# A change to a kernel

A Trainium2 kernel in raw Bass. Each change is traced through the code before it is run; then its result is given, and at the end why.

## The inputs

From the reference program:

~~~python
kernel_name = 'mk_early_fusion_d2_tok_img768_r4_3024fa'
~~~

The reference program's inputs, by name, type and shape:

~~~text
x: float32 [16, 3, 128, 128]
txt: float32 [16, 32, 192]
L0_tok_ln_weight: float32 [3840]
L0_tok_ln_bias: float32 [3840]
L0_tok_proj_weight: float32 [192, 3840]
L0_tok_proj_bias: float32 [192]
L0_attn_W_reduce: float32 [192, 96]
L0_attn_b_reduce: float32 [96]
L0_attn_W_qkv: float32 [96, 288]
L0_attn_b_qkv: float32 [288]
L0_attn_W_proj: float32 [96, 192]
L0_attn_b_proj: float32 [192]
L0_ffn_w_router: float32 [192, 8]
L0_ffn_wi: float32 [8, 192, 768]
L0_ffn_wo: float32 [8, 768, 192]
L1_attn_w_qkv: float32 [576, 192]
L1_attn_w_proj: float32 [192, 192]
L1_attn_b_proj: float32 [192]
L1_ffn_slot_params: float32 [192, 8, 4]
L1_ffn_scale: float32 []
L1_ffn_W_down: float32 [8, 192, 24]
L1_ffn_b_down: float32 [8, 24]
L1_ffn_W_up: float32 [8, 24, 192]
L1_ffn_b_up: float32 [8, 192]
~~~

## The kernel

This version passes the check below. Parts that the changes do not touch are left out, as marked.

~~~python
from contextlib import ExitStack
import concourse.bass as bass
from concourse import mybir
ALU = mybir.AluOpType
ACT = mybir.ActivationFunctionType
F32 = mybir.dt.float32
AX_X = mybir.AxisListType.X
AX_XY = mybir.AxisListType.XY
B, C, IMG, PATCH = 16, 3, 128, 16
SIDE = IMG // PATCH
IMG_TOK = SIDE * SIDE
TXT_TOK = 32
# ... lines 13 to 23 left out
J, NB, QB = 4, 3, 32
TOK = NB * 128
TILES = J * NB
# ... lines 27 to 32 left out
S = 2 * N
# ... lines 34 to 68 left out
def build(nc, xin, xhalo, txt, wtok, wtok2, lnw, lnb, tokbias, consts, wred, bred, wqkv0, bqkv0, wproj0, bproj0,
          wrouter, wi, wo, wq1, wkv1, wproj1, bproj1, slots, lscale, wdown, bdown, wup, bup, out):
    with ExitStack() as ctx:
        def sb(name, shape, dt=F32):
            return ctx.enter_context(nc.sbuf_tensor("sb_" + name, shape, dt))
        sems = {}
        def sem(name):
            if name not in sems:
                sems[name] = ctx.enter_context(nc.semaphore(name))
            return sems[name]
        def need(eng, name, count):
            if count > 0:
                eng.wait_ge(sem(name), count)
# ... lines 82 to 88 left out
        h = sb("h", [128, J, NB, D])
# ... lines 90 to 92 left out
        p_var = sb("p_var", [128, 8 + 3 * NB * J + 2 * PS_])
# ... lines 94 to 115 left out
        stat6 = sb("stat6", [128, NB, 6])
        mv_a = sb("mv_a", [128, J, NB, 2])
        rs_a = sb("rs_a", [128, J, NB])
        sd_a = sb("sd_a", [128, J, NB])
        mv_r = sb("mv_r", [128, J, NB, 2])
        dm_r = sb("dm_r", [128, NB])
        rs_r = sb("rs_r", [128, J, NB])
        xn = sb("xn", [128, NB, D])
        xnT = sb("xnT", [HD, 2, TOK])
        xrT = sb("xrT", [C1 + 1, TOK + 8])
        qT = sb("qT", [C1, TOK + 8])
        smax = sb("smax", [128, NGRP, 4 * GRP])
        ssum = sb("ssum", [128, NGRP, 4 * GRP])
        oT = sb("oT", [WP, 3, TOK])
        mid = sb("attn0_hidT_attn1", [128, 9216])
        k_exp = mid[0:C1, 0:1536].rearrange("c (r t) -> c r t", r=GRP)
        v_exp = mid[:, 1536:4608].rearrange("k (q b s c) -> k q b s c", q=2, b=4, s=SEGS)
        prob = mid[:, 4608:7680].rearrange("t (q g b r k) -> t q g b r k", q=2, g=NGRP, b=4, r=GRP)
        probT = mid[:, 7680:9216].rearrange("k (g b t) -> k g b t", g=NGRP, b=4)
        w_router = sb("w_router", [HD, 2, E])
        xn2 = sb("xn2", [128, J, NB, D])
        logits = sb("logits", [128, J + 1, NB, E])
        choice = sb("choice", [128, J, 5, 2 * E])
        r_exp = sb("r_exp", [128, TILES, E])
        r_sums = sb("r_sums", [128, 2, TILES])
        r_sum = sb("r_first_sum", [128, J, E])
        r_top = sb("r_top", [128, 3, NB])
        r_e = sb("r_e", [128, 2, NB, E])
        slot_of = sb("slot_of", [128, TILES, E])
        gate_of = sb("gate_of", [128, TILES, E])
        turn_space = sb("onehot_combT", [128, TILES * E // 2 * 128])
        onehot = turn_space[:, 0:2 * NB * E * CAP].rearrange("t (q b s) -> t q b s", q=2, b=NB)
        x_sq = turn_space[:, 0:4 * nx].rearrange("k (q t n) -> k q t n", q=4, t=KT)
        x_ss = turn_space[:, 4 * nx:4 * nx + 512].rearrange("k (q n) -> k q n", q=2)
        w_pT = turn_space[0:HD, 5 * nx:5 * nx + 2 * WP].rearrange("k (a c) -> k a c", a=2)
        combT = turn_space[:].rearrange("s (i e t) -> s i e t", i=TILES, e=E // 2)
        comb = sb("comb", [128, 2, E, PADCAP])
        ne = E * PAIRS * CAP
        xeT = x_space[:, 0:2 * ne].rearrange("k (a e g c) -> k a e g c", a=2, e=E, g=PAIRS)
        wi_sl = sb("wi_sl", [128, NW, WI_COLS])
        wo_sl = sb("wo_sl", [128, NW, FT, D])
        hidT = mid[:, 0:2 * FT * SLOTS].rearrange("f (q t s) -> f q t s", q=2, t=FT)
        e_out = w_space[:].rearrange("s (g e) d -> s g e d", g=PAIRS)
        w_q1 = sb("w_q1", [HD, 2, D])
        w_kv1 = sb("w_kv1", [HD, 2, 2 * D])
        w_proj1 = sb("w_proj1", [HD + 1, 2, D])
        kv1 = mid[:, 0:1152].rearrange("t (b n) -> t b n", b=NB)
        abs_k = mid[:, 1152:1152 + D]
        q1T = mid[0:HD, 1728:2496].rearrange("k (a t) -> k a t", a=2)
        kv_bd = mid[0:HD, 2496:3264].rearrange("k (b a n) -> k b a n", b=4, a=2)
        o1T = mid[0:HD + 1, 3264:4032].rearrange("k (a t) -> k a t", a=2)
        den = sb("den", [HD, 6, 8])
        mv_b = sb("mv_b", [128, NB, 2])
        rs_b = sb("rs_b", [128, NB])
        slot_raw = sb("slot_raw", [HD, 2, NP])
        slot_sq = sb("slot_sq", [HD, 2, NP])
        slot_n = sb("slot_n", [HD, 2, NP])
        slot_s = sb("slot_s", [HD, 6, 2 * PS_])
        l_scale = sb("l_scale", [HD, 1])
        w_down = sb("w_down", [HD, 2, D])
        b_down = sb("b_down", [HD, 2])
        w_up = sb("w_up", [HD, 2, D])
        b_up = sb("b_up", [128, D])
        mv_s = sb("mv_s", [128, NB, 2])
        soft_st = sb("soft_stat", [128, 10, NB])
        xs = mid[:, 4032:4608].rearrange("t (b d) -> t b d", b=NB)
        xsT = mid[0:HD, 4608:5376].rearrange("k (a t) -> k a t", a=2)
        dspT = mid[:, 5376:5472]
        dsp = mid[:, 5472:5568].rearrange("t (b s) -> t b s", b=NB)
        dsp_bd = mid[:, 5568:5952].rearrange("t (b q s) -> t b q s", b=NB, q=4)
        cmb = mid[:, 5952:6048].rearrange("t (b s) -> t b s", b=NB)
        cmbT = mid[:, 6048:6144].rearrange("s (b t) -> s b t", b=NB)
        y_t = mid[:, 6144:6912].rearrange("s (j d) -> s j d", j=J)
        x_tT = x_space[0:HD, 0:1024].rearrange("k (a s) -> k a s", a=2)
        hidS = x_space[0:HD, 1024:2048].rearrange("k (a s) -> k a s", a=2)
        cmb_bd = x_space[:, 2048:2048 + TILES * 128].rearrange("s (j b q t) -> s j b q t", j=J, b=NB, q=4)
        c_st = sb("c_st", [128, 3, NB])
        d_st = sb("d_st", [128, 3])
        def flip(dst, src):
            rows = src.shape[0]
            return nc.tensor.transpose(dst, src, ident[0:rows, 0:rows])
        def flat(x):
            return x.rearrange("p (b t) -> p b t", b=4)
        def comb_bank(j, part):
            return ((3, 2) if j == 0 else (5, 6))[part]
        def store(eng, j, b):
            eng.dma_start(out[4 * j + b].rearrange("(k t) d -> t k d", k=NB), h[QB * b:QB * b + QB, j]
                          ).then_inc(sem("stored"), 16)
        block = ctx.enter_context(nc.Block())
        @block.sync
        def _(sp):
            def load_images(n):
                q = n % NX
                if n >= NX:
                    sp.wait_ge(sem("tok_ps"), (n - NX) // 2 + 1)
                sp.dma_start(x_k[:, q, 0:KT - 1], xin[n]).then_inc(sem(f"x_in{q}"), 16)
                sp.dma_start(x_k[0:HALO2, q, KT - 1], xhalo[n]).then_inc(sem(f"x_in{q}"), 16)
            def load_expert(e):
# ... lines 214 to 239 left out
            sp.dma_start(h[:, :, 2], txt.rearrange("(j b) t d -> (b t) j d", j=J)).then_inc(sem("txt_in"), 16)
# ... lines 241 to 243 left out
            for dst, src in [(w_red[:, :, 0:C1], wred), (w_red[:, :, C1:], wrouter), (b_red[:], bred), (w_qkv0[0:C1], wqkv0),
# ... lines 245 to 247 left out
                sp.dma_start(dst, src).then_inc(sem("attn0_in"), 16)
# ... lines 249 to 253 left out
            for dst, src in [(w_q1[:], wq1), (w_kv1[:], wkv1), (w_proj1[0:HD], wproj1),
# ... lines 255 to 257 left out
                sp.dma_start(dst, src).then_inc(sem("layer1_in"), 16)
# ... lines 259 to 262 left out
            for j in range(J):
# ... lines 264 to 268 left out
        def _(gp):
            def add_power(dst, var, rows, width, eps, n):
                own = p_var[0:rows, at[0]:at[0] + width]
                at[0] += width
                gp.tensor_scalar(own, var, eps, None, ALU.add).then_inc(sem("p_var"), 1)
                gp.wait_ge(sem("p_var"), n)
                return gp.tensor_tensor(dst, own, half[0:rows, 0:width], ALU.pow)
            at = [0]
            sets = [0]
            def then(ins):
                sets[0] += 1
                ins.then_inc(sem("setup"), 1)
                gp.wait_ge(sem("setup"), sets[0])
            then(gp.memset(prob[:], 0.0))
            then(gp.memset(half[:], -0.5))
            then(gp.memset(sel[:], 0.0))
            for c in range(4):
                then(gp.memset(sel[32 * c:32 * c + 1], 1.0))
            then(gp.memset(x_k[HALO2:128, :, KT - 1], 0.0))
            gp.sem_inc(sem("x_pad"), 1)
            then(gp.memset(xrT[:], 0.0))
            then(gp.memset(qT[:], 0.0))
            then(gp.memset(qmask[:], 0.0))
            then(gp.memset(masks[:], 0.0))
            then(gp.memset(xrT[C1:C1 + 1], 1.0))
            then(gp.memset(oT[C1:WP], 1.0))
            then(gp.memset(comb[:], 0.0))
            then(gp.memset(w_space[:, W_TILES:], 0.0))
            for b in range(4):
                then(gp.memset(qmask[QB * b:QB * b + QB, b:b + 1], 1.0))
            for a in (0, 64):
                then(gp.memset(masks[a:a + QB, 1, a:a + 64], 1.0))
                then(gp.memset(masks[a + QB:a + 64, 1, a + QB:a + 64], 1.0))
                then(gp.memset(masks[a:a + QB, 2, a + QB:a + 64], 1.0))
                then(gp.memset(masks[a:a + 64, 3, a:a + 64], 1.0))
            gp.wait_ge(sem("cst_in"), 16)
            gp.tensor_copy(w_eff[:, :, D], const("mult")).then_inc(sem("mult_ready"), 1)
            for a in (0, 64):
                then(gp.tensor_copy(masks[a:a + 64, 0, a:a + 64], const("tri", 64)[:, 0:64]))
            gp.sem_inc(sem("pads_zero"), 1)
            calls = [0]
            def token_scale(n):
                calls[0] += 1
                gp.wait_ge(sem("tok_var"), n + 1)
                add_power(tok_stat[:, n % 2, 4:5], tok_stat[:, n % 2, 3:4], 128, 1, LN_EPS, calls[0]
                          ).then_inc(sem("tok_rs"), 1)
            def norm_scale(name, j, dst, mv):
# ... lines 316 to 337 stand in the diff
            gp.wait_ge(sem("eo_ps"), 2 * E)
            gp.memset(o1T[HD:HD + 1, 0], 1.0).then_inc(sem("pads_zero"), 1)
            gp.wait_ge(sem("pads_zero"), 2)
            def soft_scale(j):
                gp.wait_ge(sem("s_var"), 2 * j + 2)
# ... lines 343 to 349 stand in the diff
        def _(pe):
            def free(**counts):
                for name, count in counts.items():
                    pe.wait_ge(sem(name), count)
            def patch_tile(j, blk, t):
                bank, at = TOK_AT[j][blk]
                rows = 128 if t < KT - 1 else HALO2
                for b in range(4):
                    cols = slice(IMG_TOK * (b % 2) + QB * blk, IMG_TOK * (b % 2) + QB * blk + QB)
                    nc.tensor.matmul(PS[QB * b:QB * b + QB, bank, at:at + D + 1], x_k[0:rows, (2 * j + b // 2) % NX, t, cols],
                                     w_eff[0:rows, t], start=(t == 0), stop=(t == KT - 1))
            def weight_sums():
                pe.wait_ge(sem("lnwb_in"), 32)
                for t in range(KT):
                    for k in range(5 * t, min(5 * t + 5, W_TILES)):
                        if k in W_CHUNKS:
                            pe.wait_ge(sem(f"wtok_in{W_CHUNKS.index(k)}"), 16)
                        if k < WIDE_TILES:
                            nc.tensor.matmul(PS[:, 0, 0:D], ln_b[:, k:k + 1].to_broadcast([128, 128]), w_tok[:, k],
                                             start=(k == 0), stop=False)
                        else:
                            m = k - WIDE_TILES
                            c = m % 4 * 32
                            nc.tensor.matmul(PS[c:c + 32, 2, 0:D], ln_b[:, k:k + 1].to_broadcast([128, 32]), w_tok[:, k],
                                             start=(m < 4), stop=(m > W_TILES - WIDE_TILES - 4))
                    if t == KT - 1:
                        pe.wait_ge(sem("wtok2_in"), 16)
                        nc.tensor.matmul(PS[0:32, 2, 0:D], ln_b[0:HALO2, W_TILES:W_TILES + 1].to_broadcast([HALO2, 32]),
                                         w_tok2[:], start=False, stop=True)
                    if t == 0:
                        pe.wait_ge(sem("cst_in"), 16)
                    pe.wait_ge(sem("w_eff"), t + 1)
                    rows, c = (128 if t < KT - 1 else HALO2), t % 4 * 32
                    mm = nc.tensor.matmul(PS[c:c + 32, 1, 0:D], ones[0:rows, 0:32], w_eff[0:rows, t, 0:D],
                                          start=(t < 4), stop=(t >= 4))
                    if t == KT - 1:
                        mm.then_inc(sem("sums_ps"), 1)
                    if t == 3:
                        pe.wait_ge(sem("x_in0"), 32)
                        pe.wait_ge(sem("x_in1"), 32)
                        pe.wait_ge(sem("mult_ready"), 1)
                    for u in FIRST_TILES.get(t, ()):
# ... lines 392 to 433 left out
            def turn_inputs(j):
                if j == 0:
                    pe.wait_ge(sem("bias_row"), 2)
                for blk in range(NB):
                    pe.wait_ge(sem("a_xn"), NB * j + blk + 1)
                    for kh in range(2):
                        dst = flat(PS[0:HD, kh, 0:TOK])[:, :, blk * QB:(blk + 1) * QB]
                        mm = flip(dst, xn[:, blk, kh * HD:(kh + 1) * HD])
                mm.then_inc(sem("a_xnT_ps"), 1)
# ... lines 443 to 501 left out
            def count_choices(j):
                pe.wait_ge(sem("r_choice"), 2 * j + 2)
                dst = PS[:, 4, TOK:TOK + NB * 2 * E].rearrange("t (b e) -> t b e", b=NB)
                nc.tensor.matmul(dst, masks[:, 0], choice[:, j, 0:5:2], start=True, stop=False, skip_group_check=True)
                nc.tensor.matmul(dst[:, 1:3], masks[:, 1], choice[:, j, 0:2], start=False, stop=False, skip_group_check=True)
                nc.tensor.matmul(dst[:, 0:2], masks[:, 2], choice[:, j, 3:5], start=False, stop=False, skip_group_check=True)
                nc.tensor.matmul(dst[:, :, E:], masks[:, 3], r_sum[:, j].unsqueeze(1).to_broadcast([128, NB, E]),
                                 start=False, stop=True, skip_group_check=True).then_inc(sem("r_count_ps"), 1)
            def dispatch(j):
                use = DISP_USE[j]
                banks = DISP_BANKS[use % 3]
                for blk in range(NB):
                    pe.wait_ge(sem("r_xn"), NB * j + blk + 1)
                    pe.wait_ge(sem("onehot"), NB * j + blk + 1)
                    for hf in range(2):
                        rows = slice(64 * hf, 64 * hf + 64)
                        mm = nc.tensor.matmul(PS[:, banks[hf], 0:E * CAP], xn2[rows, j, blk, 0:128], onehot[rows, j % 2, blk],
                                              start=(blk == 0), stop=(blk == NB - 1), skip_group_check=True)
                mm.then_inc(sem("disp_ps"), 1)
            def dispatch_tails(p):
                use = TAIL_USE[p]
                banks = DISP_BANKS[use % 3]
                for blk in range(NB):
                    for z in range(2):
                        if blk == 0:
                            pe.wait_ge(sem("r_xn"), NB * (2 * p + z) + NB)
                            pe.wait_ge(sem("onehot"), NB * (2 * p + z) + NB)
                        for hf in range(2):
                            rows = slice(64 * hf, 64 * hf + 64)
                            mm = nc.tensor.matmul(PS[z * DT:(z + 1) * DT, banks[hf], 0:E * CAP], xn2[rows, 2 * p + z, blk, 128:D],
# ... lines 532 to 591 left out
            def turn_linear(j):
                need(pe, "b_q1T", j)
                for blk in range(NB):
                    pe.wait_ge(sem("b_xn"), NB * j + blk + 1)
                    for kh in range(2):
                        mm = flip(PS[0:HD, kh, blk * 128:(blk + 1) * 128], xn[:, blk, kh * HD:(kh + 1) * HD])
                mm.then_inc(sem("b_xnT_ps"), 1)
# ... lines 599 to 642 left out
            def linear_outputs(j):
# ... lines 644 to 647 left out
                for mh in range(2):
                    for b in range(4):
                        dst = PS[0:HD, 1 + mh, 0:TOK].rearrange("k (x b t) -> k b x t", x=NB, b=4)[:, b]
                        src = q1T[:, mh].rearrange("k (x b t) -> k b x t", x=NB, b=4)[:, b]
                        mm = nc.tensor.matmul(dst, kv_bd[:, b, mh], src, start=True, stop=True)
# ... lines 653 to 666 left out
            def turn_soft(j):
                pe.wait_ge(sem("moe_h"), 2 * J)
# ... lines 669 to 695 left out
            def soft_hidden(a, b):
                pe.wait_ge(sem("s_xtT"), b)
                if a == 0:
                    pe.wait_ge(sem("b_q1T"), J)
                    pe.wait_ge(sem("b_o1T"), J)
# ... lines 701 to 707 left out
            def slot_outputs(j):
                pe.wait_ge(sem("s_hidm"), 4 if j == J - 1 else 2)
                if j == 0:
                    pe.wait_ge(sem("b_h"), 2 * J)
                if j == 1:
                    pe.wait_ge(sem("s_xtT"), J)
# ... lines 714 to 718 left out
            def token_outputs(j):
                pe.wait_ge(sem("s_yt"), j + 1)
                pe.wait_ge(sem("s_cmbbd"), j + 1)
                if j == 0:
                    pe.wait_ge(sem("s_lgT"), J)
                    pe.wait_ge(sem("s_dexp"), J)
# ... lines 725 to 962 left out
        def _(act):
# ... lines 964 to 980 left out
            def keep_inputs(j):
                act.wait_ge(sem("a_xnT_ps"), j + 1)
# ... lines 983 to 998 left out
            def keep_keys(j):
# ... lines 1000 to 1002 left out
                for r in range(GRP):
                    nc.scalar.activation(k_exp[:, r], PS[0:C1, 0, 0:TOK], ACT.Copy, scale=hm[:, r:r + 1]
# ... lines 1005 to 1011 left out
            def exp_scores(j, g):
                act.wait_ge(sem("a_sub"), NGRP * j + g + 1)
                pr = prob[:, j % 2, g].rearrange("t b r k -> t (b r) k")[:, :, 0:SEG]
                nc.scalar.activation(pr, pr, ACT.Exp, scale=SCALE0).then_inc(sem("a_exp"), 1)
# ... lines 1016 to 1051 left out
            def keep_linear_inputs(j):
                act.wait_ge(sem("b_xnT_ps"), j + 1)
# ... lines 1054 to 1232 left out
            for j in range(J):
# ... lines 1234 to 1237 left out
        def _(ve):
            def fold_weights():
# ... lines 1240 to 1243 left out
                for t in range(KT - 1):
                    shifts = range(5 * t, 5 * t + 5) if t < KT_IN else range(5 * t, 5 * t + 1)
                    for k in shifts:
                        if k > 0 and k in W_CHUNKS:
                            ve.wait_ge(sem(f"wtok_in{W_CHUNKS.index(k)}"), 16)
                        dst = w_eff[:, t, 0:D]
                        if k == shifts[0]:
                            ins = ve.tensor_scalar(dst, w_tok[:, k], ln_w[:, k:k + 1], None, ALU.mult)
                        else:
                            ve.wait_ge(sem("fold"), n)
                            ins = ve.scalar_tensor_tensor(dst, w_tok[:, k], ln_w[:, k:k + 1], dst, ALU.mult, ALU.add)
# ... lines 1255 to 1260 left out
                ve.tensor_scalar(w_eff[0:HALO2, KT - 1, 0:D], w_tok2[:], ln_w[0:HALO2, W_TILES:W_TILES + 1], None,
                                 ALU.mult).then_inc(sem("w_eff"), 1)
            def keep_sums():
                ve.wait_ge(sem("spread_ps"), 1)
                ve.wait_ge(sem("tokbias_in"), 16)
                ve.tensor_tensor(bias_row[:], PS[:, 0, 0:D], tok_bias[:], ALU.add).then_inc(sem("bias_row"), 1)
                ve.tensor_copy(col_sum[:], PS[:, 0, D:2 * D]).then_inc(sem("bias_row"), 1)
                ve.wait_ge(sem("bias_row"), 2)
            def token_rows(n):
                bank, at = TOK_AT[n // 2][n % 2]
                ps, st = PS[:, bank, at:at + D + 1], tok_stat[:, n % 2]
                sq = PS[:, bank, SQ_AT + n % 2:SQ_AT + n % 2 + 1]
                ve.wait_ge(sem("tok_ps"), n // 2 + 1)
                ve.tensor_scalar(st[:, 0:1], ps[:, D:D + 1], -1.0 / PATCH_DIM, None, ALU.mult).then_inc(sem("tok_m"), 1)
                ve.wait_ge(sem("tok_m"), 2 * n + 1)
                ve.tensor_tensor(st[:, 2:3], st[:, 0:1], st[:, 0:1], ALU.mult).then_inc(sem("tok_m"), 1)
                ve.scalar_tensor_tensor(tok_mid[:, n % 2], col_sum[:], st[:, 0:1], ps[:, 0:D], ALU.mult, ALU.add
                                        ).then_inc(sem("tok_mid"), 1)
                ve.wait_ge(sem("tok_m"), 2 * n + 2)
                ve.scalar_tensor_tensor(st[:, 3:4], sq, 1.0 / PATCH_DIM, st[:, 2:3], ALU.mult, ALU.subtract
                                        ).then_inc(sem("tok_var"), 1)
            def token_write(n):
                ve.wait_ge(sem("tok_rs"), n + 1)
                ve.wait_ge(sem("tok_mid"), n + 1)
                ve.scalar_tensor_tensor(h[:, n // 2, n % 2], tok_mid[:, n % 2], tok_stat[:, n % 2, 4:5], bias_row[:],
                                        ALU.mult, ALU.add).then_inc(sem("h_tok"), 1)
            stats = [0]
            def moments(name, j, mv):
                for blk in range(NB):
                    ve.bn_stats(stat6[:, blk], h[:, j, blk]).then_inc(sem("stat6"), 1)
                for blk in range(NB):
                    stats[0] += 1
                    ve.wait_ge(sem("stat6"), stats[0])
                    ve.bn_aggr(mv[:, blk], stat6[:, blk]).then_inc(sem(name + "_mv"), 1)
            def normalize(name, j, dst, mv, scale):
                for blk in range(NB):
                    ve.tensor_scalar(dst[:, blk], h[:, j, blk], mv[:, blk, 0:1], scale[:, blk:blk + 1], ALU.subtract, ALU.mult
                                     ).then_inc(sem(name), 1)
            def first_moments(j):
                ve.wait_ge(sem("h_tok"), 2 * j + 2)
                if j == 0:
                    ve.wait_ge(sem("txt_in"), 16)
# ... lines 1303 to 1310 stand in the diff
                ve.tensor_copy(w_px[:, D:D + E], PS[0:WP, 7, 2 * WP:2 * WP + E]).then_inc(sem("w_px"), 1)
                ve.tensor_copy(w_px[C1:C1 + E, D + E:PX], ident[C1:C1 + E, C1:C1 + E]).then_inc(sem("w_px"), 1)
                ve.tensor_copy(col_router[:], PS[:, 7, 2 * WP + E:2 * WP + 2 * E]).then_inc(sem("col_router"), 1)
                ve.wait_ge(sem("col_router"), 1)
            def head_values():
                ve.wait_ge(sem("attn0_in"), 16 * ATTN0_DMAS)
                ve.tensor_tensor(w_v4[:].rearrange("c r (g k) -> c r g k", g=NGRP),
                                 w_qkv0[:, 2 * C1:3 * C1].rearrange("c (g k) -> c g k", g=NGRP).unsqueeze(1)
                                 .to_broadcast([C1 + 1, GRP, NGRP, 32]),
                                 v_mask[:].unsqueeze(2).to_broadcast([C1 + 1, GRP, NGRP, 32]), ALU.mult).then_inc(sem("w_v4"), 1)
            every_key = [128, 4 * GRP, SEG]
            def score_view(g):
                return PS[:, 5 + g, 0:TOK].rearrange("t (h k) -> t h k", k=SEG)
            def prob_view(j, g):
                return prob[:, j % 2, g].rearrange("t b r k -> t (b r) k")[:, :, 0:SEG]
            def score_max(j, g):
                n = NGRP * j + g
                ve.wait_ge(sem("a_s_ps"), j + 1)
                ve.tensor_reduce(smax[:, g], score_view(g), AX_X, ALU.max).then_inc(sem("a_max"), 1)
                ve.wait_ge(sem("a_max"), n + 1)
                need(ve, "a_probT_ps", n + 1 - 2 * NGRP)
                if n == 0:
                    ve.wait_ge(sem("pads_zero"), 1)
                ve.tensor_tensor(prob_view(j, g), score_view(g), smax[:, g].unsqueeze(2).to_broadcast(every_key), ALU.subtract
                                 ).then_inc(sem("a_sub"), 1)
            def score_norm(j, g):
                n = NGRP * j + g
                ve.wait_ge(sem("a_exp"), n + 1)
                ve.tensor_reduce(ssum[:, g], prob_view(j, g), AX_X, ALU.add).then_inc(sem("a_sum"), 1)
                ve.wait_ge(sem("a_sum"), 2 * n + 1)
                ve.reciprocal(ssum[:, g], ssum[:, g]).then_inc(sem("a_sum"), 1)
                ve.wait_ge(sem("a_sum"), 2 * n + 2)
                ve.tensor_tensor(prob_view(j, g), prob_view(j, g), ssum[:, g].unsqueeze(2).to_broadcast(every_key), ALU.mult
                                 ).then_inc(sem("a_prob"), 1)
            steps = [0]
            def then(ins):
                steps[0] += 1
                ins.then_inc(sem("r_step"), 1)
                ve.wait_ge(sem("r_step"), steps[0])
            def wide(x, n=NB):
                return x.unsqueeze(2).to_broadcast([128, n, E])
            def add_attention(j):
                ve.wait_ge(sem("a_proj_ps"), j + 1)
                px = PS[:, 2:4].rearrange("t a c -> t (a c)").rearrange("t (b c) -> t b c", c=256)[:, 0:NB]
                ve.tensor_tensor(h[:, j], h[:, j], px[:, :, 0:D], ALU.add).then_inc(sem("a_h"), 1)
                ve.wait_ge(sem("a_sd"), j + 1)
                then(ve.tensor_tensor(logits[:, j], px[:, :, D + E:PX], wide(sd_a[:, j]), ALU.mult))
                ve.tensor_tensor(logits[:, j], logits[:, j], px[:, :, D:D + E], ALU.add).then_inc(sem("r_part"), 1)
            def route_moments(j):
                ve.wait_ge(sem("a_h"), j + 1)
                moments("r", j, mv_r[:, j])
            def route_logits(j):
                ve.wait_ge(sem("r_mv"), NB * j + NB)
                then(ve.tensor_tensor(dm_r[:], mv_a[:, j, :, 0], mv_r[:, j, :, 0], ALU.subtract))
# ... lines 1365 to 1373 stand in the diff
                return choice[:, j, 0:5:2, E:]
            def choose_first(j):
                lg = logits[:, J]
                ve.wait_ge(sem("r_logit"), j + 1)
                then(ve.tensor_reduce(r_top[:, 0], lg, AX_X, ALU.max))
                then(ve.tensor_tensor(r_exp[:, NB * j:NB * j + NB], lg, wide(r_top[:, 0]), ALU.subtract))
            def scale_routes(j):
                own = r_exp[:, NB * j:NB * j + NB]
                ve.wait_ge(sem("r_rs"), j + 1)
                ve.tensor_tensor(own, own, wide(rs_r[:, j]), ALU.mult).then_inc(sem("r_shift"), 1)
            def choose(j):
                lg = logits[:, J]
                rev = const("rev").unsqueeze(1).to_broadcast([128, NB, E])
                def pick(src, best, dst):
                    then(ve.tensor_tensor(r_e[:, 0], src, wide(best), ALU.is_equal))
                    then(ve.tensor_tensor(r_e[:, 0], r_e[:, 0], rev, ALU.mult))
                    then(ve.tensor_reduce(r_top[:, 1], r_e[:, 0], AX_X, ALU.max))
                    then(ve.tensor_tensor(dst, r_e[:, 0], wide(r_top[:, 1]), ALU.is_equal))
                pick(lg, r_top[:, 0], first_of(j))
                then(ve.scalar_tensor_tensor(r_e[:, 1], first_of(j), -3e38, lg, ALU.mult, ALU.add))
                ve.tensor_reduce(r_sum[:, j], first_of(j).rearrange("t b e -> t e b"), AX_X, ALU.add).then_inc(sem("r_choice"), 1)
                then(ve.tensor_reduce(r_top[:, 2], r_e[:, 1], AX_X, ALU.max))
                pick(r_e[:, 1], r_top[:, 2], second_of(j))
                ve.tensor_tensor(choice[:, j, 1:4:2], choice[:, j, 0:3:2], choice[:, j, 2:5:2], ALU.add).then_inc(sem("r_choice"), 1)
            def place(j):
                a = NB * j
                ve.wait_ge(sem("r_count_ps"), j + 1)
                count = PS[:, 4, TOK:TOK + NB * 2 * E].rearrange("t (b e) -> t b e", b=NB)
                then(ve.tensor_tensor(r_e[:, 0], first_of(j), count[:, :, 0:E], ALU.mult))
                ve.tensor_tensor(r_e[:, 1], second_of(j), count[:, :, E:], ALU.mult).then_inc(sem("r_counted"), 1)
                ve.wait_ge(sem("r_counted"), j + 1)
                then(ve.scalar_tensor_tensor(slot_of[:, a:a + NB], r_e[:, 0], -1.0, r_e[:, 1], ALU.add, ALU.add))
            def gates():
                ve.wait_ge(sem("r_exp"), J)
                then(ve.tensor_reduce(r_sums[:, 0], r_exp[:], AX_X, ALU.add))
                then(ve.reciprocal(r_sums[:, 1], r_sums[:, 0]))
                then(ve.tensor_tensor(r_exp[:], r_exp[:], wide(r_sums[:, 1], TILES), ALU.mult))
                for j in range(J):
                    then(ve.tensor_tensor(gate_of[:, NB * j:NB * j + NB], first_of(j), second_of(j), ALU.add))
                then(ve.tensor_tensor(gate_of[:], gate_of[:], r_exp[:], ALU.mult))
            iota = const("iota").unsqueeze(1).to_broadcast([128, E, CAP])
            def slots_of(i):
# ... lines 1416 to 1433 left out
                                 slot_sq[:].rearrange("k a (n s) -> k a s n", n=NS), AX_X, ALU.add).then_inc(sem("slot_step"), 1)
                ve.wait_ge(sem("slot_step"), 2)
                ve.tensor_scalar(slot_s[:, 0], slot_s[:, 3], TINY, None, ALU.max).then_inc(sem("slot_ss"), 1)
                ve.wait_ge(sem("slot_rs"), 1)
                ve.tensor_tensor(slot_s[:, 5], slot_s[:, 3], slot_s[:, 4], ALU.mult).then_inc(sem("slot_step"), 1)
                ve.wait_ge(sem("slot_step"), 3)
                ve.tensor_scalar(slot_s[:, 1], slot_s[:, 5], L2_EPS, None, ALU.add).then_inc(sem("slot_step"), 1)
                ve.wait_ge(sem("slot_step"), 4)
                ve.reciprocal(slot_s[:, 2], slot_s[:, 1]).then_inc(sem("slot_step"), 1)
                ve.wait_ge(sem("slot_step"), 5)
                ve.tensor_scalar(slot_s[:, 5], slot_s[:, 2], l_scale[:], None, ALU.mult).then_inc(sem("slot_step"), 1)
                ve.wait_ge(sem("slot_step"), 6)
                for a in range(2):
                    ve.tensor_tensor(slot_n[:, a].rearrange("k (n s) -> k n s", n=NS),
                                     slot_raw[:, a].rearrange("k (n s) -> k n s", n=NS),
                                     slot_s[:, 5, a * PS_:(a + 1) * PS_].unsqueeze(1).to_broadcast([HD, NS, PS_]), ALU.mult
                                     ).then_inc(sem("slot_n"), 1)
            def build_comb(i):
                need(ve, "combT_ps", i - 1)
                if i == 0:
                    ve.wait_ge(sem("pads_zero"), 1)
                cm = comb[:, i % 2, :, 0:CAP]
                ve.tensor_tensor(cm, iota, slots_of(i), ALU.is_equal).then_inc(sem("comb_hot"), 1)
                ve.wait_ge(sem("comb_hot"), i + 1)
                ve.tensor_tensor(cm, cm, gate_of[:, i].unsqueeze(2).to_broadcast([128, E, CAP]), ALU.mult).then_inc(sem("comb"), 1)
            def keep_expert(e):
                if e == 0:
                    ve.wait_ge(sem("pads_zero"), 1)
                for hf in range(2):
                    ve.wait_ge(sem("eo_ps"), 2 * e + hf + 1)
                    for z in range(2):
                        ve.tensor_copy(e_out[64 * (e % 2):64 * (e % 2) + CAP, hf * 4 + z:hf * 4 + z + 3:2, e // 2],
                                       PS[64 * z:64 * z + CAP, 4 + hf, 0:2 * D].rearrange("s (g d) -> s g d", g=2)
                                       ).then_inc(sem("e_out"), 1)
            def add_experts(j, part):
                ve.wait_ge(sem("moe_ps"), 2 * j + part + 1)
                if part == 0:
                    ve.tensor_tensor(h[:, j, 0:2], h[:, j, 0:2],
                                     PS[:, comb_bank(j, 0), 0:2 * D].rearrange("t (b d) -> t b d", b=2), ALU.add
                                     ).then_inc(sem("moe_h"), 1)
                else:
                    ve.tensor_tensor(h[:, j, 2], h[:, j, 2], PS[:, comb_bank(j, 1), 0:D], ALU.add).then_inc(sem("moe_h"), 1)
# ... lines 1476 to 1485 stand in the diff
                ve.tensor_reduce(abs_k, kv1[:, :, 0:D].rearrange("t b n -> t n b"), AX_X, ALU.add,
                                 apply_absolute_value=True).then_inc(sem("b_absk"), 1)
            def query_norms(j):
                ve.wait_ge(sem("b_q1T"), j + 1)
                for mh in range(2):
                    ve.tensor_reduce(den[:, 0, 4 * mh:4 * mh + 4], q1T[:, mh].rearrange("k (x b t) -> k b x t", x=NB, b=4),
                                     AX_XY, ALU.add, apply_absolute_value=True).then_inc(sem("b_den"), 1)
                ve.wait_ge(sem("b_den"), 5 * j + 2)
                ve.tensor_scalar(den[:, 1], den[:, 0], L1_EPS, None, ALU.max).then_inc(sem("b_den"), 1)
            def norm_products(j):
                ve.wait_ge(sem("b_ka_ps"), j + 1)
                ve.tensor_scalar(den[:, 2], PS[0:HD, 6, 300:308], L1_EPS, None, ALU.max).then_inc(sem("b_knorm"), 1)
                ve.wait_ge(sem("b_knorm"), j + 1)
                ve.wait_ge(sem("b_den"), 5 * j + 3)
                ve.reciprocal(den[:, 3:5], den[:, 1:3]).then_inc(sem("b_den"), 1)
                ve.wait_ge(sem("b_den"), 5 * j + 4)
                ve.tensor_tensor(den[:, 5], den[:, 3], den[:, 4], ALU.mult).then_inc(sem("b_den"), 1)
            def scale_queries(j):
                ve.wait_ge(sem("b_den"), 5 * j + 5)
                for mh in range(2):
                    qv = q1T[:, mh].rearrange("k (x b t) -> k x b t", x=NB, b=4)
                    by = den[:, 5, 4 * mh:4 * mh + 4].unsqueeze(1).unsqueeze(3).to_broadcast([HD, NB, 4, QB])
                    ve.tensor_tensor(qv, qv, by, ALU.mult).then_inc(sem("b_qs"), 1)
            def own_heads(j):
                l1m = const("l1mask", HD).unsqueeze(1).unsqueeze(1).to_broadcast([HD, 4, 2, HD])
                ve.wait_ge(sem("b_kvp_ps"), j + 1)
                need(ve, "b_oT_ps", j)
                ve.tensor_tensor(kv_bd[:], PS[0:HD, 1:5, 0:D].rearrange("k b (a n) -> k b a n", a=2), l1m, ALU.mult
                                 ).then_inc(sem("b_kvbd"), 1)
            def add_linear(j, part):
                ve.wait_ge(sem("b_proj_ps"), 2 * j + part + 1)
                if part == 0:
                    ve.tensor_tensor(h[:, j, 0:2], h[:, j, 0:2], PS[:, 3, 0:2 * D].rearrange("t (b d) -> t b d", b=2), ALU.add
                                     ).then_inc(sem("b_h"), 1)
                else:
                    ve.tensor_tensor(h[:, j, 2], h[:, j, 2], PS[:, 4, 0:D], ALU.add).then_inc(sem("b_h"), 1)
            def soft_moments(j):
                ve.wait_ge(sem("b_h"), 2 * j + 2)
                moments("s", j, mv_s)
                ve.wait_ge(sem("s_mv"), NB * j + NB)
                ve.tensor_scalar(soft_st[:, 0], mv_s[:, :, 1], LN_EPS, None, ALU.add).then_inc(sem("s_var"), 1)
                ve.tensor_scalar(soft_st[:, 1], mv_s[:, :, 1], TINY, None, ALU.max).then_inc(sem("s_var"), 1)
            def soft_norm(j):
# ... lines 1529 to 1538 left out
                normalize("s_xs", j, xs, mv_s, soft_st[:, 4])
# ... lines 1540 to 1546 left out
            def token_shift(j):
                ve.wait_ge(sem("s_soft"), 5 * j + 1)
                ve.tensor_tensor(cmb[:], cmb[:], c_st[:, 0].unsqueeze(2).to_broadcast([128, NB, NP]), ALU.subtract
# ... lines 1550 to 1592 left out
            keep_sums()
            token_rows(0)
            token_rows(1)
            token_write(0)
            token_write(1)
            first_moments(0)
            head_values()
            first_norm(0)
            token_rows(2)
            token_rows(3)
            token_write(2)
            token_write(3)
            first_moments(1)
            first_norm(1)
            token_rows(4)
            token_rows(5)
            token_write(4)
            score_max(0, 0)
            score_max(0, 1)
            token_write(5)
            first_moments(2)
            score_norm(0, 0)
            score_norm(0, 1)
            score_max(0, 2)
            first_norm(2)
            score_norm(0, 2)
            token_rows(6)
            token_rows(7)
            token_write(6)
            token_write(7)
            first_moments(3)
            keep_projection()
            score_max(1, 0)
            score_max(1, 1)
            score_max(1, 2)
            first_norm(3)
            score_norm(1, 0)
            score_norm(1, 1)
            score_norm(1, 2)
            add_attention(0)
            route_moments(0)
            route_logits(0)
# ... lines 1635 to 1641 stand in the diff
            score_norm(2, 0)
            score_norm(2, 1)
            score_max(2, 2)
            mark_slots(0)
            add_attention(1)
            route_moments(1)
# ... lines 1648 to 1654 stand in the diff
            score_max(3, 1)
            score_norm(3, 0)
            score_norm(3, 1)
            place(1)
            mark_slots(1)
            score_max(3, 2)
            add_attention(2)
            score_norm(3, 2)
            route_moments(2)
# ... lines 1664 to 1670 stand in the diff
            route_moments(3)
# ... lines 1672 to 1678 stand in the diff
            keep_tails(0)
            scale_routes(3)
            keep_tails(1)
            gates()
            slot_norms()
            build_comb(0)
            build_comb(1)
            for e in range(E):
                keep_expert(e)
                if e < 5:
                    build_comb(2 * e + 2)
                    build_comb(2 * e + 3)
# ... lines 1691 to 1701 stand in the diff
            add_experts(2, 1)
# ... lines 1703 to 1709 stand in the diff
            add_experts(3, 1)
            linear_moments(3)
            own_heads(1)
            query_norms(1)
            add_linear(0, 0)
            norm_products(1)
# ... lines 1716 to 1722 stand in the diff
            norm_products(2)
            scale_queries(2)
            add_linear(1, 0)
            soft_max(0)
            token_shift(0)
            add_linear(1, 1)
            slot_weights(0)
            own_heads(2)
            soft_moments(1)
            token_weights(0)
            soft_norm(1)
            key_norms(3)
            add_linear(2, 0)
            soft_max(1)
            add_linear(2, 1)
            slot_weights(1)
            token_shift(1)
            soft_moments(2)
            query_norms(3)
            norm_products(3)
            scale_queries(3)
            soft_norm(2)
            own_heads(3)
            token_weights(1)
            soft_max(2)
            token_shift(2)
            slot_weights(2)
            add_linear(3, 0)
            add_linear(3, 1)
            soft_moments(3)
            token_weights(2)
            soft_norm(3)
            soft_max(3)
            token_shift(3)
            slot_weights(3)
            token_weights(3)
            keep_own(0, 0, 3)
            add_up_bias(0)
            keep_own(1, 3, 4)
            add_up_bias(1)
            add_soft(0)
# ... lines 1764 to 1856 left out
~~~

## The check

Each version is built for the chip and then run in the instruction-level simulator with its race detector on. The run must end, and the outputs must be finite and agree with the reference within bounds. A version can fail by a data race, a semaphore race, a deadlock, NaN or inf, wrong values, a read of memory that it has not written, or a refusal by the build. The simulator fills memory that was never written with NaN and refuses most reads of bytes that still belong to an earlier tile.

## Change 1, to the kernel above

~~~diff
--- before.py
+++ after.py
@@ -316,22 +316,34 @@
                 calls[0] += 1
                 gp.wait_ge(sem(name + "_mv"), NB * j + NB)
                 add_power(dst, mv[:, :, 1], 128, NB, LN_EPS, calls[0]).then_inc(sem(name + "_rs"), 1)
+            def normalize(name, j, dst, mv, scale, ready):
+                gp.wait_ge(sem(ready), j + 1)
+                for blk in range(NB):
+                    gp.tensor_scalar(dst[:, blk], h[:, j, blk], mv[:, blk, 0:1], scale[:, blk:blk + 1], ALU.subtract, ALU.mult
+                                     ).then_inc(sem(name), 1)
+            def first_norm(j):
+                norm_scale("a", j, rs_a[:, j], mv_a[:, j])
+                need(gp, "a_xnT_ps", j)
+                normalize("a_xn", j, xn, mv_a[:, j], rs_a[:, j], "a_rs")
+            def route_norm(j):
+                norm_scale("r", j, rs_r[:, j], mv_r[:, j])
+                normalize("r_xn", j, xn2[:, j], mv_r[:, j], rs_r[:, j], "r_rs")
             token_scale(0)
             token_scale(1)
-            norm_scale("a", 0, rs_a[:, 0], mv_a[:, 0])
+            first_norm(0)
             token_scale(2)
             token_scale(3)
-            norm_scale("a", 1, rs_a[:, 1], mv_a[:, 1])
+            first_norm(1)
             token_scale(4)
             token_scale(5)
-            norm_scale("a", 2, rs_a[:, 2], mv_a[:, 2])
+            first_norm(2)
             token_scale(6)
             token_scale(7)
-            norm_scale("a", 3, rs_a[:, 3], mv_a[:, 3])
-            norm_scale("r", 0, rs_r[:, 0], mv_r[:, 0])
-            norm_scale("r", 1, rs_r[:, 1], mv_r[:, 1])
-            norm_scale("r", 2, rs_r[:, 2], mv_r[:, 2])
-            norm_scale("r", 3, rs_r[:, 3], mv_r[:, 3])
+            first_norm(3)
+            route_norm(0)
+            route_norm(1)
+            route_norm(2)
+            route_norm(3)
             calls[0] += 1
             gp.wait_ge(sem("slot_ss"), 1)
             add_power(slot_s[:, 4], slot_s[:, 0], HD, 2 * PS_, 0.0, calls[0]).then_inc(sem("slot_rs"), 1)
@@ -343,7 +355,9 @@
                 gp.tensor_tensor(soft_st[:, 2:4].rearrange("t a b -> t (a b)"), soft_st[:, 0:2].rearrange("t a b -> t (a b)"),
                                  half[:, 0:2 * NB], ALU.pow).then_inc(sem("s_rs"), 1)
             for j in range(J):
+                need(gp, "b_xnT_ps", j)
                 norm_scale("b", j, rs_b[:], mv_b)
+                normalize("b_xn", j, xn, mv_b, rs_b, "b_rs")
             for j in range(J):
                 soft_scale(j)
         @block.tensor
@@ -1303,8 +1317,6 @@
                 moments("a", j, mv_a[:, j])
             def first_norm(j):
                 ve.wait_ge(sem("a_rs"), j + 1)
-                need(ve, "a_xnT_ps", j)
-                normalize("a_xn", j, xn, mv_a[:, j], rs_a[:, j])
                 ve.scalar_tensor_tensor(sd_a[:, j], mv_a[:, j, :, 1], LN_EPS, rs_a[:, j], ALU.add, ALU.mult).then_inc(sem("a_sd"), 1)
             def keep_projection():
                 ve.wait_ge(sem("w_px_ps"), 1)
@@ -1365,9 +1377,6 @@
                 then(ve.tensor_tensor(logits[:, J], wide(dm_r[:]), col_router[:].unsqueeze(1).to_broadcast([128, NB, E]), ALU.mult))
                 ve.wait_ge(sem("r_part"), j + 1)
                 ve.tensor_tensor(logits[:, J], logits[:, J], logits[:, j], ALU.add).then_inc(sem("r_logit"), 1)
-            def route_norm(j):
-                ve.wait_ge(sem("r_rs"), j + 1)
-                normalize("r_xn", j, xn2[:, j], mv_r[:, j], rs_r[:, j])
             def first_of(j):
                 return choice[:, j, 0:5:2, 0:E]
             def second_of(j):
@@ -1476,10 +1485,6 @@
             def linear_moments(j):
                 ve.wait_ge(sem("moe_h"), 2 * j + 2)
                 moments("b", j, mv_b)
-            def linear_norm(j):
-                ve.wait_ge(sem("b_rs"), j + 1)
-                need(ve, "b_xnT_ps", j)
-                normalize("b_xn", j, xn, mv_b, rs_b)
             def key_norms(j):
                 ve.wait_ge(sem("b_kv"), NB * j + NB)
                 need(ve, "b_ka_ps", j)
@@ -1635,7 +1640,6 @@
             choose_first(0)
             choose(0)
             scale_routes(0)
-            route_norm(0)
             score_max(2, 0)
             score_max(2, 1)
             place(0)
@@ -1648,7 +1652,6 @@
             route_logits(1)
             choose_first(1)
             choose(1)
-            route_norm(1)
             score_norm(2, 2)
             score_max(3, 0)
             scale_routes(1)
@@ -1664,7 +1667,6 @@
             route_logits(2)
             choose_first(2)
             choose(2)
-            route_norm(2)
             scale_routes(2)
             place(2)
             add_attention(3)
@@ -1672,7 +1674,6 @@
             route_logits(3)
             choose_first(3)
             choose(3)
-            route_norm(3)
             mark_slots(2)
             place(3)
             mark_slots(3)
@@ -1691,11 +1692,9 @@
             add_experts(0, 0)
             add_experts(0, 1)
             linear_moments(0)
-            linear_norm(0)
             add_experts(1, 0)
             add_experts(1, 1)
             linear_moments(1)
-            linear_norm(1)
             add_experts(2, 0)
             query_norms(0)
             key_norms(0)
@@ -1703,7 +1702,6 @@
             linear_moments(2)
             own_heads(0)
             norm_products(0)
-            linear_norm(2)
             scale_queries(0)
             add_experts(3, 0)
             key_norms(1)
@@ -1716,7 +1714,6 @@
             scale_queries(1)
             add_linear(0, 1)
             soft_moments(0)
-            linear_norm(3)
             soft_norm(0)
             key_norms(2)
             query_norms(2)
~~~

### Trace

1. The hunks, in order.
 - Pool gains `normalize`, `first_norm` and `route_norm`. They touch `h`, `mv_a`, `mv_r`, `rs_a`, `rs_r`, `xn`, `xn2`, and the semaphores `a_rs`, `r_rs`, `a_xn`, `r_xn`, `a_xnT_ps`.
 - The eight `norm_scale` calls on Pool become `first_norm(0..3)` and `route_norm(0..3)`.
 - Pool's layer-1 loop gains `need(gp, "b_xnT_ps", j)` and `normalize("b_xn", j, xn, mv_b, rs_b, "b_rs")`.
 - Vector's `first_norm` loses its need and its normalize, and keeps the `a_rs` wait and `sd_a`.
 - Vector's `route_norm` goes, with its `r_rs` wait.
 - Vector's `linear_norm` goes, with its waits on `b_rs` and `b_xnT_ps`.
 - The call sites of `route_norm(0..3)` and `linear_norm(0..3)` go.

2. Is the new instruction legal on Pool? `gp.tensor_scalar(dst[:, blk], h[:, j, blk], mv[:, blk, 0:1], scale[:, blk:blk + 1], ALU.subtract, ALU.mult)` has only SBUF operands, so the PSUM ban on GpSimd does not bite. All are F32 and both scalars are [128, 1]. `add_power` already issues a `tensor_scalar` on Pool, though with an immediate. The Trainium skill does not say that pointer scalars are barred there. No refusal is visible.

3. Read-after-write on the scale inside Pool. `norm_scale` ends in `.then_inc(sem(name + "_rs"), 1)` on the pow. `normalize` opens with `gp.wait_ge(sem(ready), j + 1)`. For j=0 the value is 1 and for j=3 it is 4, one increment per call. The wait is met only by the pow that wrote the scale.

4. Are `h` and the means visible to Pool? For "a", `first_moments(0)` waits on `h_tok` 2 and `txt_in` 16, then `bn_stats` reads `h` and `bn_aggr` increments `a_mv`. Pool waits on `a_mv` 3, so the `h` writes precede it through Vector. For "r", `route_moments` waits on `a_h` j+1 first. For "b", `linear_moments` waits on `moe_h` 2j+2. Each count is NB*j+NB: 3, 6, 12 for j=0, 1, 3. All the reads have producers before them.

5. Is `h` overwritten while Pool reads it? `add_attention(j)` waits on `a_proj_ps` j+1. That result is made from the transposed `xn`, and `turn_inputs` waits on `a_xn` up to 3j+3. `add_experts(j)` waits on `moe_ps`, which needs expert outputs, hence dispatch, hence `pe.wait_ge(sem("r_xn"), NB * j + blk + 1)`. `add_linear(j)` waits on `b_proj_ps`, and that data comes through `b_xn` of the same j. The residual writes stay behind the Pool reads by data flow.

6. Is `xn` overwritten while TensorE transposes it? For "a", `need(gp, "a_xnT_ps", j)` gives 1, 2, 3 before groups 1, 2, 3. For "b", the need on `b_xnT_ps` gives the same. For b with j=0 no need is issued, but Pool already waited on `eo_ps` 2*E. The expert outputs depend on all routing, so on attention groups 0..3, whose transposes read `xn`. `xn2` has its own slice per j.

7. Deadlock in the first layer? Pool's `first_norm(1)` waits on `a_xnT_ps` 1, which TensorE raises after `a_xn` 3, raised by Pool's `first_norm(0)`. It stands before `token_scale(4)`. Vector formerly held the same wait before `token_rows(4)`, so nothing later on Vector was feeding it. `first_norm(3)` waits on `a_xnT_ps` 3, before `route_norm(0)`. Vector used to wait for that before `route_moments(0)`. No new cycle appears there.

8. Deadlock in layer 1? Pool at j=3 waits on `b_xnT_ps` 3, then runs `soft_scale(0)`. Vector's `soft_norm(0)` used to stand after `linear_norm(3)`, which held the same wait. `turn_linear(2)` needs `b_q1T` 2 and `b_xn` 9, both obtainable earlier. No cycle shows.

9. Are the statistics overwritten too early? `mv_a` is `[128, J, NB, 2]` and `mv_r` is likewise, one slice per j. `rs_a` and `rs_r` too. In contrast `mv_b = sb("mv_b", [128, NB, 2])` and `rs_b = sb("rs_b", [128, NB])` have a single slice. `rs_b` is now written and read by Pool alone. Between the readers and the next pow stands Pool's `p_var` wait in `add_power`, on an increment of a Pool instruction issued after those reads, so that reuse is harmless.

10. `mv_b` is different. Vector writes it in `ve.bn_aggr(mv[:, blk], stat6[:, blk])` and Pool now reads `mv[:, blk, 0:1]` in three instructions after the pow. By hand for groups 0 and 1: `linear_moments(0)` raises `b_mv` to 3. Pool passes, does add, a `p_var` wait, pow, a `b_rs` wait of 1, then three tensor_scalars raising `b_xn` to 3. Vector meanwhile runs `add_experts(1, 0)` (wait `moe_ps` 3), `add_experts(1, 1)` (wait `moe_ps` 4), then `linear_moments(1)`: `moe_h` 4, the `stat6` counts, `bn_aggr` into `mv_b`. No wait on `b_rs`, `b_xn` or `b_xnT_ps` is left on this path. The removed `linear_norm(0)` used to read `mv_b` on Vector's own queue, after `b_rs` 1.

11. Can something indirect close it? Only if TensorE's combine for group 1 stood behind `turn_linear(0)`, so that `moe_ps` 4 implied `b_xn` 3. TensorE's call order is left out. Combine of group 1 has no data need for `b_xn` of group 0.

12. The middle trip: `linear_moments(2)` follows `query_norms(0)` and `key_norms(0)`, whose waits `b_q1T` 1 and `b_kv` 3 prove only group 0 normalised. Group 1 needs `b_xn` 6, and the only other gate is `moe_ps` 6. The last trip: `linear_moments(3)` follows `key_norms(1)` with `b_kv` 6, which shows group 1 done. Group 2 needs `b_xn` 9 and only `moe_ps` 8 stands before it. All three trips would need the hidden order to place every `turn_linear(j)` before the combine of j+1. Nothing printed does that, and no semaphore was added for it.

13. Does Vector lose other ordering? `sd_a` still has the `a_rs` wait. `scale_routes` still waits on `r_rs`. `slot_norms`, and the soft statistics in `mv_s` and `soft_st`, use buffers of their own. The loss is confined to `mv_b`.

14. Weighing up: operand rules, semaphore counts, `xn`, `h` and deadlock checks close. The write-after-read on `mv_b` between Vector's `bn_aggr` of group j+1 and Pool's normalisation of group j is open on the printed lines. A race detector should report it even where timing happens to keep the values right, ahead of any wrong value. The forecast is a data race on `mv_b`, with the hidden TensorE order the only way out.

Verdict before the run: it fails with a data race (chance of passing: 8 in 100).

### Result

The version failed with a data race.

~~~text
RaceCondition: Single-core race (core 0)
WRITE(sb_mv_b) without proper synchronization with prior op READ(sb_mv_b) which is Pool instruction #96, but this WRITE is only synchronized with Pool instructions through #94.
Prior Instruction I-331 :  PL TensorScalarPtr wait:S[b_mv]>=3 out=[dt.float32@sb_p_var_set+40:[[52, 128], [1, 3]]] in=[dt.float32@sb_mv_b_set+1:[[6, 128], [2, 3]], 0.00001] op0=AluOpType.add reverse0=False op1=AluOpType.bypass reverse1=False apply_transpose=False is_tensor_scalar_addr=False is_scalar_tensor_tensor=False is_tensor_tensor_scan=False negate_second_output=False  update:S[p_var]++1
Current Instruction I-4267 : DVE BNStatsAggregate wait:S[stat6]>=28 out=[dt.float32@sb_mv_b_set:[[6, 128], [1, 2]]] in=[dt.float32@sb_stat6_set:[[18, 128], [1, 6]]]  update:S[b_mv]++1
~~~

## Trying a fix

Step 10 found this. `stat6` 28 is 24 earlier counts, three for "b" group 0, then group 1's first `bn_aggr`; Pool #96 is group 0's variance add, ahead of the three `normalize` reads. The write of group j+1 must wait for `b_xn` 3j+3.

~~~diff
--- before.py
+++ after.py
@@ -1485,4 +1485,5 @@
             def linear_moments(j):
                 ve.wait_ge(sem("moe_h"), 2 * j + 2)
+                need(ve, "b_xn", NB * j)
                 moments("b", j, mv_b)
             def key_norms(j):
~~~

Before groups 1, 2 and 3 the new need asks for `b_xn` 3, 6 and 9, which follow every Pool read of the previous `mv_b`, the variance add included. The removed `linear_norm` calls held Vector at the same places for `b_rs` and `b_xnT_ps`, so no new cycle appears. The later `b_xn` increments follow the counted ones on Pool. The remaining risk is a later fault in the soft layer or in left-out lines, hidden by this early stop. Chance of passing: 90 in 100.

The patched version passed the check.

The pass confirms that the wait on `b_xn` closes the reported race with no deadlock on this input; the patched version was not run on a chip. It cures the fault and keeps the normalisations on Pool. It gives up an overlap: the three `bn_stats` of a group, which write `stat6`, wait too, though the write to `mv_b` in `bn_aggr` alone needs it. Giving `mv_b` a slice per group is another place to mend. The waits for groups 2 and 3 were not tested alone. The new waits do not stand at the same places as the removed calls: `linear_norm(0)`, `linear_norm(1)` and `linear_norm(2)` each stood earlier on Vector, between the `linear_moments` of their group and that of the next.

## Why change 1 failed

The deciding rule is in the Trainium skill's "Trainium Architecture — The Big Picture": engines run in parallel, ordered only by semaphores, and unsynchronised access to shared memory is a hazard. Before the change, `linear_norm(0)` stood in between: its wait on `b_rs` put the pow, and so the add, before Vector went on, and the mean reads, then Vector's own, were covered by the wait on `moe_h` 4 in `linear_moments(1)`, raised by a later Vector instruction. A chip is exposed to it; not run.

The trace in hindsight. The forecast was right. Steps 10 to 12 decided it and hold: one `mv_b` slice, the next group's `bn_aggr`, and no wait left on Pool.

Steps 10 and 14 followed the three mean reads; the message names the earlier variance read by the add, which step 10 listed as "add" without testing it. The same missing `b_rs` wait exposes it.

Step 11 left a doubt over the left-out TensorE order. The message settles it for group 1. The later trips in step 12 were not reported separately; the patched version guards them with the same line.

The trace named no second fault, and none showed. The simulator pass of the patched version agrees with the closures on `xn`, `h`, operands and deadlock, but settles nothing about a chip.

To carry over. When a consumer moves to another engine, list each wait removed with it and check every buffer that the moved code reads and the old engine writes again, whether it has one slice or a few in rotation. Include reads the moved code did not contain, such as the variance read that only the removed `b_rs` wait ordered.
